# A change to a kernel

A Trainium2 kernel in raw Bass for eight cores. Each change is traced through the code before it is run; then its result is given, and at the end why.

## The inputs

From the reference program:

~~~python
kernel_name = 'mk_dlrm_tower_d1_rec_r8_b6b7fd'
~~~

The reference program's inputs, by name, type and shape, before any split over the cores:

~~~text
dense_ctx: float32 [1024, 16]
ids: int32 [1024, 32]
tbl_0: float32 [1250, 16]
tbl_1: float32 [1000, 16]
tbl_2: float32 [1250, 16]
tbl_3: float32 [12500, 16]
tbl_4: float32 [12500, 16]
tbl_5: float32 [1250, 16]
tbl_6: float32 [12500, 16]
tbl_7: float32 [125000, 16]
tbl_8: float32 [1000, 16]
tbl_9: float32 [12500, 16]
tbl_10: float32 [1000, 16]
tbl_11: float32 [1000, 16]
tbl_12: float32 [12500, 16]
tbl_13: float32 [12500, 16]
tbl_14: float32 [12500, 16]
tbl_15: float32 [1250, 16]
tbl_16: float32 [125000, 16]
tbl_17: float32 [125000, 16]
tbl_18: float32 [12500, 16]
tbl_19: float32 [125000, 16]
tbl_20: float32 [12500, 16]
tbl_21: float32 [1250, 16]
tbl_22: float32 [1250, 16]
tbl_23: float32 [1250, 16]
tbl_24: float32 [1000, 16]
tbl_25: float32 [12500, 16]
tbl_26: float32 [1250, 16]
tbl_27: float32 [12500, 16]
tbl_28: float32 [125000, 16]
tbl_29: float32 [125000, 16]
tbl_30: float32 [125000, 16]
tbl_31: float32 [1250, 16]
W_top1: float32 [272, 512]
b_top1: float32 [512]
W_top2: float32 [512, 256]
b_top2: float32 [256]
W_top3: float32 [256, 1]
L0_rec_W0: float32 [128, 1024]
L0_rec_b0: float32 [128]
L0_rec_W1: float32 [128, 2048]
L0_rec_b1: float32 [128]
L0_rec_W2: float32 [128, 2048]
L0_rec_b2: float32 [128]
~~~

## The kernel

This version passes the check below. Parts that the changes do not touch are left out, as marked.

~~~python
from contextlib import ExitStack
import concourse.bass as bass
from concourse import mybir
F32 = mybir.dt.float32
F32R = mybir.dt.float32r
I32 = mybir.dt.int32
ALU = mybir.AluOpType
ACT = mybir.ActivationFunctionType
AXIS = mybir.AxisListType
CORES = 8
FIELDS, EMB, P = 32, 16, 128
# ... lines 12 to 28 stand in the diff
INSIDE = {"1B": "0C", "1C": "0D", "1D": "0E"}
LAST = MAIN[-1]
# ... lines 31 to 84 stand in the diff
        def sb(name, shape, dt=F32):
            return ctx.enter_context(nc.sbuf_tensor(name, shape, dt))
        def ps(name, shape):
            return ctx.enter_context(nc.psum_tensor(name, shape, F32))
        def sem(name):
            return ctx.enter_context(nc.semaphore(name))
        NS, NN = len(SPLIT), len(NATIVE)
# ... lines 92 to 101 stand in the diff
        zlo = sb("zlo", [P, S_RING, 2 * WIDE], F32R)
        z16 = sb("z16", [96, WIDE])
        z16s = sb("z16s", [96, WIDE], F32R)
        w0 = sb("w0", [P, 4, P])
        w16 = sb("w16", [96, P])
        w16s = sb("w16s", [96, P], F32R)
        w_hi = sb("w_hi", [P, 2, 2 * NS, P], F32R)
        w_lo = sb("w_lo", [P, 2, 2 * NS, P], F32R)
        w_nat = sb("w_nat", [P, 2, 2 * NN, P])
        bias = sb("bias", [P, 3])
        kept = [sb(f"kept_{c}", [P, 2, WIDE]) for c in "ab"]
        zsum = sb("zsum", [P, 2, SAMPLES])
        t3 = sb("t3", [P, 2])
        tb1 = sb("tb1", [P, 4])
        tb2 = sb("tb2", [P, 2])
        a1 = sb("a1", [P, 4, SAMPLES])
        a2 = sb("a2", [P, 2, SAMPLES])
        y_out = sb("y_out", [1, SAMPLES])
        stage = 2 * NS * P
        unused = xrep[1][:, :, :].rearrange("p t n -> p (t n)")
        warm = z_ring[:, Z_RING - 1, 0:P]
        w_stage = [unused[:, 0:stage].rearrange("p (t o) -> p t o", o=P),
                   xrep[0][:, 0:NS, WIDTH[0]:WIDTH[0] + 2 * P]]
# ... lines 125 to 163 stand in the diff
        top_in = sem("top_in")
        rows_made = sem("rows_made")
        rows_in = [sem(f"rows_in_{c}") for c in NAMES.lower()]
# ... lines 167 to 181 stand in the diff
        wlo_ready = sem("wlo_ready")
        z_ready = sem("z_ready")
# ... lines 184 to 186 left out
        pe_done = sem("pe_done")
# ... lines 188 to 196 left out
        a1_dve = sem("a1_dve")
        a2_act = sem("a2_act")
# ... lines 199 to 204 stand in the diff
            return z_ring[:, RING.index((step, i)) % Z_RING, 0:2 * WIDTH[chunk(step)]]
        def slot(step, i):
            return S_ITEMS.index((step, i)) % S_RING
        def hi_of(step, i):
            return zhi[:, slot(step, i), 0:2 * WIDTH[chunk(step)]]
        def lo_of(step, i):
            return zlo[:, slot(step, i), 0:2 * WIDTH[chunk(step)]]
        def before(items, item, n):
# ... lines 213 to 219 stand in the diff
        def low_slot_free(eng, step, i):
            old = before(S_ITEMS, (step, i), S_RING)
            if old:
                eng.wait_ge(pe_done, PE[old[0], f"L{old[1]}"])
        def as_staged(w, n):
            return w[:, n].rearrange("p (t k) o -> p t (k o)", k=2) if n else w[:, n]
        block = ctx.enter_context(nc.Block())
        @block.sync
        def _(sp):
# ... lines 229 to 312 stand in the diff
            sp.wait_ge(out_stored, 16)
        TOP_LOADS = 7
        @block.gpsimd
# ... lines 316 to 322 stand in the diff
                    ).then_inc(rows_in[q], 16)
            def low(step, i):
                pool.wait_ge(hi_ready, HI[step, i])
                low_slot_free(pool, step, i)
                nc.gpsimd.tensor_tensor(lo_of(step, i), z_pair_of(step, i),
                                        hi_of(step, i).bitcast(F32), ALU.subtract).then_inc(lo_pool_ready, 1)
            def sum_part(step):
                q, part = chunk(step), layer(step) - 1
# ... lines 331 to 333 left out
                width = WIDTH[q] // 2
                for n in range(3):
                    nc.gpsimd.tensor_tensor(v[:, 0:width], v[:, 0:width], v[:, width:2 * width],
# ... lines 337 to 343 stand in the diff
            GATHERS_AFTER = {"1A": (0, 8), "2A": (0, 0, 4)}
            SUM_AT = {"2A": "1A", "1B": "2A", "1C": "1B", "2B": "1C", "1D": "2B", "2C": "1D", "1E": "2C",
                      "2D": "1E", "2E": "2D"}
            pool.wait_ge(ids_in, 16)
            nc.gpsimd.tensor_tensor(
                rows[...], ids[:, 0, :], ids[:, 1, :], ALU.add).then_inc(rows_made, 1)
            pool.wait_ge(rows_made, 1)
# ... lines 351 to 357 stand in the diff
                        gathers += GATHERS_AFTER[step][k]
                    if i == RELU_AFTER and step in SUM_AT:
                        sum_part(SUM_AT[step])
            assert gathers == GATHERS
        @block.scalar
# ... lines 363 to 372 stand in the diff
                if old:
                    act.wait_ge(pe_done, PE[old[0], f"H{old[1]}"])
                    low_made(act, *old)
                copy(hi_of(step, i), z_pair_of(step, i)).then_inc(hi_ready, 1)
            def high16(step):
                act.wait_ge(z_ready, Z[step, "16"])
                if chunk(step):
                    act.wait_ge(pe_done, PE["0" + NAMES[chunk(step) - 1], "16"])
                w = WIDTH[chunk(step)]
                copy(z16s[:, 0:w], z16[:, 0:w]).then_inc(hi_ready, 1)
# ... lines 383 to 389 stand in the diff
                        act.wait_ge(sum_pool, SUM["2" + NAMES[c - 2]])
                    nc.scalar.activation(v[:, 1, :], yy[:, :], ACT.Relu,
                                         bias=bias[:, 2:3]).then_inc(y_read, 1)
                    return
                on, off = (up, down) if n == 0 else (down, up)
                to = h[c]
                if n == 0 and h_bank[c] in h_bank[:c]:
                    act.wait_ge(z_ready, Z["2" + NAMES[h_bank.index(h_bank[c])], Z_ORDER[-1]])
                nc.scalar.activation(to[on, :], yy[on, :], ACT.Relu, bias=bias[on, n:n + 1])
                nc.scalar.activation(to[off, :], yy[on, :], ACT.Relu,
                                     bias=bias[on, n:n + 1]).then_inc(h_ready, 1)
                if c >= 2 and n == 0:
# ... lines 402 to 443 stand in the diff
                nc.scalar.activation(a1[:, m, :], top1_bank[m][:, 0:SAMPLES], ACT.Relu,
                                     bias=tb1[:, m:m + 1]).then_inc(a1_act, 1)
            act.wait_ge(top2_done, 1)
            nc.scalar.activation(a2[:, 0, :], top2_bank[0][:, 0:SAMPLES], ACT.Relu,
                                 bias=tb2[:, 0:1]).then_inc(a2_act, 1)
        @block.vector
        def _(dve):
            def slot_free(step, i):
                old = before(RING, (step, i), Z_RING)
                if not old:
                    return
# ... lines 455 to 461 stand in the diff
            def z_pair(step, i):
                c, n = chunk(step), layer(step)
                if i == Z_ORDER[0]:
                    dve.wait_ge(h_ready, H[f"{n - 1}{step[1]}"])
                if n == 1:
                    dve.wait_ge(xrep_in[c % 2][i // 2], 32 * (c // 2 + 1))
                slot_free(step, i)
                nc.vector.tensor_tensor(
                    z_pair_of(step, i).rearrange("p (t n) -> p t n", t=2),
                    xrep[c % 2][:, 2 * i:2 * i + 2, 0:WIDTH[c]],
                    h[c][:, None, :].to_broadcast([P, 2, WIDTH[c]]), ALU.mult).then_inc(z_ready, 1)
            def low(step, i):
                dve.wait_ge(hi_ready, HI[step, i])
# ... lines 475 to 512 stand in the diff
            dve.wait_ge(w0_in, 3 * 16)
            nc.vector.tensor_tensor(w0[...], w0[...], w0m, ALU.add).then_inc(w0_ready, 1)
            dve.wait_ge(w16_in, 3 * 16)
            nc.vector.tensor_tensor(w16[...], w16[...], w16m, ALU.add).then_inc(w0_ready, 1)
            dve.wait_ge(whi_ready, 1)
            dve.wait_ge(w0_ready, 2)
# ... lines 519 to 555 stand in the diff
            for m in (1, 3):
                dve.wait_ge(top1_done, m + 1)
                nc.vector.tensor_scalar(a1[:, m, :], top1_bank[m][:, 0:SAMPLES], tb1[:, m:m + 1], 0.0,
                                        ALU.add, ALU.max).then_inc(a1_dve, 1)
            dve.wait_ge(top2_done, 2)
            nc.vector.tensor_scalar(a2[:, 1, :], top2_bank[1][:, 0:SAMPLES], tb2[:, 1:2], 0.0,
                                    ALU.add, ALU.max).then_inc(a2_dve, 1)
            dve.wait_ge(top3_done, 1)
# ... lines 564 to 598 stand in the diff
                    pe.wait_ge(y_read, Y[old])
            def layer0(step):
                y_free(step)
                yy, width = y_of(step), WIDTH[chunk(step)]
                for i in range(2):
                    pe.wait_ge(z_ready, Z[step, i])
                    for k in range(2):
                        op = nc.tensor.matmul(yy, w0[:, 2 * i + k, :],
                                              z_pair_of(step, i)[:, k * width:(k + 1) * width],
                                              start=(i == 0 and k == 0), stop=False)
                    op.then_inc(pe_done, 1)
                pe.wait_ge(lo_dve_ready, LO_DVE[step, "16"])
                nc.tensor.matmul(yy, w16s[:, :], z16s[:, 0:width], start=False, stop=True).then_inc(pe_done, 1)
# ... lines 612 to 618 stand in the diff
                    terms = [(w_nat[:, n, 2 * at + k, :], z_pair_of(step, i), k) for k in range(2)]
                else:
                    at = SPLIT.index(i)
                    if kind == "H":
                        pe.wait_ge(hi_ready, HI[step, i])
# ... lines 624 to 628 left out
                for t, (w, z, k) in enumerate(terms):
                    op = nc.tensor.matmul(y_of(step), w, z[:, k * width:(k + 1) * width],
                                          start=(first and t == 0),
                                          stop=(final and t == len(terms) - 1))
# ... lines 633 to 655 stand in the diff
                if step == "2A":
                    pe.wait_ge(native_in[1], 16)
                    pe.wait_ge(wlo_ready, 3)
# ... lines 659 to 665 stand in the diff
                        if m == 3:
# ... lines 667 to 680 stand in the diff
                nc.tensor.matmul(top1_bank[m][:, 0:SAMPLES], t1[:, 1, m * P:(m + 1) * P], zsum[:, 1, :],
# ... lines 682 to 700 left out
def kernel(**inputs):
# ... lines 702 to 708 left out
    w0 = a["L0_rec_W0"].reshape(P, FIELDS, FIELDS)
# ... lines 710 to 716 left out
    low = np.arange(16)
# ... lines 718 to 724 left out
    first = np.array([sum(sizes[:f]) for f in range(FIELDS)], np.int32)
# ... lines 726 to 729 left out
    first = laid_out(np.broadcast_to(first, (SAMPLES, FIELDS)))
    ids = [np.stack([laid_out(v), first], axis=1) for v in a["ids"].reshape(CORES, SAMPLES, FIELDS)]
    part = np.arange(P)
    takes = [part, part + 16] + [part + part // FIELDS + 4 * j for j in range(4)]
    select = np.zeros((FIELDS, SLOTS, P), np.float32)
# ... lines 735 to 737 left out
        "eye": np.concatenate([np.tile(np.eye(CHUNK_S[0], dtype=np.float32), (GROUPS[0], 1)),
                               np.repeat(np.eye(GROUPS[0], dtype=np.float32), CHUNK_S[0], axis=0)], axis=1),
        "ident": np.eye(P, dtype=np.float32), "select": select,
        "w0": tiles(w0[:, rows, near]), "w0m": tiles(mirror),
# ... lines 742 to 762 left out
~~~

## The check

Each version is built for the chip and then run in the instruction-level simulator with its race detector on. The run must end, and the outputs must be finite and agree with the reference within bounds. A version can fail by a data race, a semaphore race, a deadlock, NaN or inf, wrong values, a read of memory that it has not written, or a refusal by the build. The simulator fills memory that was never written with NaN and refuses most reads of bytes that still belong to an earlier tile.

## Change 1, to the kernel above

~~~diff
--- before.py
+++ after.py
@@ -12,17 +12,19 @@
 HALF = P // 2
 BATCH = 1024
 SAMPLES = BATCH // CORES
-CHUNK_S = (16, 32, 32, 32, 16)
+CHUNK_S = (4,) * (SAMPLES // 4)
 CHUNKS = len(CHUNK_S)
 START = [sum(CHUNK_S[:c]) for c in range(CHUNKS)]
-WIDTH = [s * EMB for s in CHUNK_S]
-WIDE = max(WIDTH)
 GROUPS = [P // s for s in CHUNK_S]
 PER_GROUP = [FIELDS // g for g in GROUPS]
-GATHER_AT = [sum(PER_GROUP[:c]) for c in range(CHUNKS + 1)]
-GATHERS = GATHER_AT[-1]
+QUAD = CHUNK_S[0]
+GATHERS = CHUNKS
 NAMES = "ABCDE"
-COPIES = P // FIELDS
+SPAN = (16, 32, 32, 32, 16)
+BEGIN = [sum(SPAN[:c]) for c in range(len(SPAN))]
+WIDTH = [s * EMB for s in SPAN]
+WIDE = max(WIDTH)
+GATHER_AT = [b // QUAD for b in BEGIN] + [GATHERS]
 PAIRS = FIELDS // 4
 DENSE, TOP1, TOP2 = 16, 512, 256
 MAIN = ("0A", "1A", "0B", "2A", "1B", "1C", "2B", "1D", "2C", "1E", "2D", "2E")
@@ -31,54 +33,79 @@
 STEPS = tuple(s for m in MAIN for s in (m, INSIDE.get(m)) if s)
 RELU_ORDER = tuple(s for m in MAIN for s in (INSIDE.get(m), m) if s)
 Z_ORDER = (2, 0, 1, 3, 4, 5, 6, 7)
-CUT = {"1B": 3, "1C": 5, "1D": 5}
-class Share:
-    def __init__(self, dve, pe, pool):
-        self.dve, self.pe, self.pool = dve.split(), pe.split(), pool
-        self.dve_lows = tuple(int(x[1:]) for x in self.dve if x[0] == "d")
-        self.split = tuple(i for i in Z_ORDER if i in self.dve_lows + pool)
-        self.native = tuple(i for i in Z_ORDER if i not in self.split)
-    def lows_until(self, i):
-        return sum(x[0] == "d" for x in self.dve[:self.dve.index(f"z{i}") + 2])
-FIRST = Share("z2 z0 z1 z3 d1 z4 z5 z6 d5 z7 d6", "N2 H0 H1 H3 L1 N4 H5 H6 L0 N7 L5 L3 L6", (0, 3))
-FIVE = Share("z2 z0 z1 z3 d1 z4 z5 z6 z7 d6", "N2 H0 H1 H3 L1 N4 L0 H5 H6 L3 N7 L6 L5", (0, 3, 5))
-SIX = Share("z2 z0 z1 z3 d1 z4 z5 z6 z7 d6", "H2 H0 H1 H3 L2 L1 N4 L0 H5 H6 N7 L3 L6 L5", (2, 0, 3, 5))
-SEVEN = Share("z2 z0 z1 z3 d1 z4 z5 z6 d4 z7 d6", "H2 H0 H1 H3 L2 L1 H4 L0 H5 H6 L4 N7 L3 L6 L5",
-              (2, 0, 3, 5))
-SIX_POOL = Share("z2 z0 z1 z3 d1 z4 z5 z6 z7", "H2 H0 H1 H3 L2 L1 N4 L0 H5 H6 N7 L3 L5 L6", (2, 0, 3, 5, 6))
-SHARE = {"1A": FIRST, "2A": FIVE, "1B": SIX, "1C": SIX_POOL, "2B": SIX, "1D": SIX_POOL, "2C": SIX,
-         "1E": FIVE, "2D": SIX, "2E": SEVEN}
-SPLIT = tuple(i for i in range(PAIRS) if any(i in s.split for s in SHARE.values()))
-NATIVE = tuple(i for i in range(PAIRS) if any(i in s.native for s in SHARE.values()))
+DVE_ORDER = {
+    "0A": "sA xA aA qA bA lA w1 sB",
+    "1A": "z2 z0 xB z1 z3 d1 z4 qB z5 z6 aB d5 z7 bB sC d6",
+    "0B": "lB w2",
+    "2A": "z2 z0 xC z1 z3 d1 z4 z5 qC z6 z7 d6",
+    "1B": "z2 aC z0 z1 bC z3 d1 z4 lC z5 z6 sD z7 d6",
+    "1C": "z2 xD z0 z1 qD z3 d1 aD z4 z5 bD z6 lD z7",
+    "2B": "z2 z0 z1 z3 d1 z4 z5 z6 sE z7 d6",
+    "1D": "z2 xE z0 z1 qE z3 d1 aE z4 z5 bE z6 lE z7",
+    "2C": "z2 z0 z1 z3 d1 z4 z5 z6 z7 d6",
+    "1E": "z2 z0 z1 z3 d1 z4 z5 z6 z7 d6",
+    "2D": "z2 z0 z1 z3 d1 z4 z5 z6 z7 d6",
+    "2E": "z2 z0 z1 z3 d1 z4 z5 z6 d4 z7 d6",
+}
+PE_ORDER = {
+    "0A": "eA fA gA tA",
+    "1A": "N2 H0 H1 eB H3 L1 N4 H5 fB H6 L0 N7 gB L5 L3 L6",
+    "0B": "tB",
+    "2A": "N2 H0 H1 eC H3 L1 N4 L0 H5 H6 fC L3 N7 L6 L5",
+    "1B": "H2 H0 gC H1 H3 L2 L1 N4 tC L0 H5 H6 N7 L3 L6 L5",
+    "1C": "H2 H0 eD H1 H3 fD L2 L1 N4 gD L0 H5 H6 tD N7 L3 L5 L6",
+    "2B": "H2 H0 H1 H3 L2 L1 N4 L0 H5 H6 N7 L3 L6 L5",
+    "1D": "H2 H0 eE H1 H3 fE L2 L1 N4 gE L0 H5 H6 tE N7 L3 L5 L6",
+    "2C": "H2 H0 H1 H3 L2 L1 N4 L0 H5 H6 N7 L3 L6 L5",
+    "1E": "N2 H0 H1 H3 L1 N4 L0 H5 H6 L3 N7 L6 L5",
+    "2D": "H2 H0 H1 H3 L2 L1 N4 L0 H5 H6 N7 L3 L6 L5",
+    "2E": "H2 H0 H1 H3 L2 L1 H4 L0 H5 H6 L4 N7 L3 L6 L5",
+}
+ACT_ORDER = {
+    "0A": "xA cA w1 tA r0A xB",
+    "1A": "h0 h1 cB h3 h5 h6 w2",
+    "0B": "tB r1A",
+    "2A": "r0B xC h0 h1 cC h3 h5 h6",
+    "1B": "h2 h0 h1 h3 r2A h5 tC h6 r0C xD",
+    "1C": "h2 h0 cD h1 h3 r1B h5 h6 tD r0D",
+    "2B": "h2 h0 h1 h3 r1C h5 h6 xE",
+    "1D": "h2 h0 cE h1 h3 r2B h5 h6 tE r0E",
+    "2C": "h2 h0 h1 h3 r1D h5 h6",
+    "1E": "h0 h1 h3 r2C h5 h6",
+    "2D": "h2 h0 h1 h3 r1E h5 h6",
+    "2E": "h2 h0 h1 h3 r2D h4 h5 h6 r2E",
+}
+POOL_ORDER = {"1A": (0, 3), "2A": (0, 3, 5), "1B": (2, 0, 3, 5), "1C": (2, 0, 3, 5, 6), "2B": (2, 0, 3, 5),
+              "1D": (2, 0, 3, 5, 6), "2C": (2, 0, 3, 5), "1E": (0, 3, 5), "2D": (2, 0, 3, 5), "2E": (2, 0, 3, 5)}
 RELU_AFTER = 3
 Z_RING, S_RING, Y_BANKS = 8, 5, 3
-WARM_GATHER, WARM_TURNED, WARM_SELECTED, WARM_FIRST, WARM_SECOND = 25, 4, 2, 6, 8
-TURN = {"0A": 1, "1A": 2, "2A": 3, "1C": 4}
-TURN_AFTER = {"1A": "L3", "2A": "H6", "1C": "H5"}
-X4, ROT16, ROT = 0, 1, 2
-SLOTS = 6
 def layer(step):
     return int(step[0])
 def chunk(step):
     return NAMES.index(step[1])
-def in_order(layer0, rest, cut):
-    items = []
-    for s in MAIN:
-        own = [(s, k) for k in (layer0 if layer(s) == 0 else rest(s))]
-        n = cut(s) if s in INSIDE else len(own)
-        items += own[:n] + [(INSIDE[s], k) for k in layer0 if s in INSIDE] + own[n:]
-    return items
-def tally(items):
-    return {item: n + 1 for n, item in enumerate(items)}
-RING = in_order((0, 1), lambda s: Z_ORDER, lambda s: Z_ORDER.index(CUT[s]) + 1)
-S_ITEMS = in_order((), lambda s: SHARE[s].split, lambda s: 0)
-Z = tally(in_order((0, "16", 1), lambda s: Z_ORDER, lambda s: Z_ORDER.index(CUT[s]) + 1))
-PE = tally(in_order((0, 1, "16"), lambda s: SHARE[s].pe, lambda s: SHARE[s].pe.index(f"H{CUT[s]}") + 1))
-HI = tally(in_order(("16",), lambda s: SHARE[s].split, lambda s: SHARE[s].split.index(CUT[s]) + 1))
-LO_DVE = tally(in_order(("16",), lambda s: SHARE[s].dve_lows, lambda s: SHARE[s].lows_until(CUT[s])))
-LO_POOL = tally(in_order((), lambda s: SHARE[s].pool, lambda s: 0))
+def pairs(order, kinds):
+    return [(s, int(word[1:])) if word[1:].isdigit() else ("0" + word[1:], kinds[word[0]])
+            for s in MAIN for word in order[s].split() if word[0] in kinds]
+def tally(named):
+    return {item: n + 1 for n, item in enumerate(named)}
+SPLIT_OF = {s: tuple(int(w[1:]) for w in ACT_ORDER[s].split() if w[0] == "h") for s in MAIN}
+NATIVE_OF = {s: tuple(i for i in Z_ORDER if i not in SPLIT_OF[s]) for s in MAIN if layer(s)}
+SPLIT = tuple(i for i in range(PAIRS) if any(i in SPLIT_OF[s] for s in MAIN))
+NATIVE = tuple(i for i in range(PAIRS) if any(i in NATIVE_OF[s] for s in MAIN if layer(s)))
+RING = pairs(DVE_ORDER, {"z": None, "a": 0, "b": 1})
+Z = tally(pairs(DVE_ORDER, {"z": None, "a": 0, "q": "16", "b": 1}))
+S_ITEMS = pairs(ACT_ORDER, {"h": None})
+HI = tally(pairs(ACT_ORDER, {"h": None, "t": "16"}))
+LO_DVE = tally(pairs(DVE_ORDER, {"d": None, "l": "16"}))
+LO_POOL = tally([(s, i) for s in MAIN if layer(s) for i in POOL_ORDER[s]])
+PE = tally([item for s in MAIN for word in PE_ORDER[s].split() if word[0] in "NHLt"
+            for item in ([("0" + word[1:], k) for k in (0, 1, "16")] if word[0] == "t" else [(s, word)])])
 H = tally([s for s in RELU_ORDER if layer(s) < 2])
 Y = tally(RELU_ORDER)
+WARM_GATHER, WARM_FIRST, WARM_SECOND = 40, 6, 8
+X4, ROT16, ROT = 0, 1, 2
+SLOTS = 6
+SELECTED = {"e": (X4, ROT16), "f": (ROT, ROT + 1), "g": (ROT + 2, ROT + 3)}
 def build(nc, ids_d, table_d, eye_d, ident_d, select_d, w0_d, w0m_d, w16_d, w16m_d, w_split_d, w_native_d, bias_d,
           dense_d, top_w1, top_b1, top_w2, top_b2, top_w3, out_d):
     with ExitStack() as ctx:
@@ -92,10 +119,12 @@
         ids = sb("ids", [P, 2, GATHERS], I32)
         rows = sb("rows", [P, GATHERS], I32)
         gathered = sb("gathered", [P, GATHERS, EMB])
-        eye = sb("eye", [P, CHUNK_S[0] + GROUPS[0]])
-        ident = sb("ident", [P, P])
-        xt = sb("xt", [P, CHUNKS, P])
-        x0 = sb("x0", [P, SLOTS, WIDE])
+        eye = sb("eye", [P, QUAD + FIELDS])
+        early = sb("early", [P, 2, WIDE])
+        rounded = sb("rounded", [P, 2 * WIDE + SLOTS * P], F32R)
+        t2 = sb("t2", [P, 4, TOP2])
+        td = sb("td", [DENSE, TOP1])
+        dense = sb("dense", [DENSE, SAMPLES])
         xrep = [sb(f"xrep_{c}", [P, FIELDS // 2, WIDE]) for c in "ab"]
         z_ring = sb("z_ring", [P, Z_RING, 2 * WIDE])
         zhi = sb("zhi", [P, S_RING, 2 * WIDE], F32R)
@@ -125,39 +154,37 @@
         w0m = unused[:, stage:stage + 4 * P].rearrange("p (j o) -> p j o", j=4)
         w16m = unused[0:96, stage + 4 * P:stage + 5 * P]
         n = stage + 5 * P
-        select_stage = unused[0:FIELDS, n:n + SLOTS * P].rearrange("p (s o) -> p s o", o=P)
-        n += SLOTS * P
-        x = unused[0:FIELDS, n:n + WIDTH[0]]
-        n += WIDTH[0]
-        spread = unused[:, n:n + EMB * FIELDS].rearrange("p (e f) -> p e f", f=FIELDS)
-        top = x0[:, :, :].rearrange("p s n -> p (s n)")
-        n1, n2 = 2 * TOP1, 2 * TOP1 + 4 * TOP2
-        t1 = top[:, 0:n1].rearrange("p (k n) -> p k n", k=2)
-        t2 = top[:, n1:n2].rearrange("p (k n) -> p k n", k=4)
-        td = top[0:DENSE, n2:n2 + TOP1]
-        dense = top[0:DENSE, n2 + TOP1:n2 + TOP1 + SAMPLES]
-        select = zhi[0:FIELDS, 0, 0:SLOTS * P].rearrange("p (s o) -> p s o", o=P)
-        x_hi, x_lo = zhi[0:FIELDS, 1, 0:WIDTH[0]], zlo[0:FIELDS, 1, 0:WIDTH[0]]
-        x_dram = [nc.dram_tensor(f"x_dram_{c}", [2 * FIELDS, WIDTH[c]], F32, kind="Internal").ap()
-                  for c in range(CHUNKS)]
+        select_stage = unused[:, n:n + SLOTS * P]
+        t1 = early[:, :, :]
+        x4, spread = early[:, 0, :], early[:, 1, :]
+        x_hi, x_lo = rounded[:, 0:WIDE], rounded[:, WIDE:2 * WIDE]
+        select = rounded[:, 2 * WIDE:2 * WIDE + SLOTS * P].rearrange("p (s o) -> p s o", o=P)
+        x_dram = [nc.dram_tensor(f"x_dram_{c}", [FIELDS, WIDTH[c]], F32, kind="Internal").ap()
+                  for c in range(len(SPAN))]
         y_all = ps("y", [P, Y_BANKS, WIDE])
         y = [y_all[:, n, :] for n in range(Y_BANKS)]
-        h_all = ps("h", [P, 4, WIDE])
+        h_all = ps("h", [P, 3, WIDE])
         h_bank = (0, 1, 2, 0, 1)
         h = [h_all[:, n, 0:w] for n, w in zip(h_bank, WIDTH)]
-        spare = h_all[:, 3, :]
-        turned = ps("turned", [P, WIDE])
-        selected_pair = [y_all[:, 1:3, 0:WIDTH[0]], h_all[:, 2:4, 0:WIDTH[0]]]
-        selected_slot = [bank[:, 0:WIDTH[0]] for bank in
-                         (h_all[:, 0, :], h_all[:, 1, :], y[1], y[2], h_all[:, 2, :], spare)]
+        picked = ps("picked", [P, 2, WIDE])
+        def bank_of(c, slot):
+            if c == 0:
+                bank = {X4: h_all[:, 1, :], ROT16: h_all[:, 2, :], ROT: picked[:, 0, :], ROT + 1: picked[:, 1, :],
+                        ROT + 2: y[1], ROT + 3: y[2]}[slot]
+            else:
+                bank = picked[:, slot % 2, :]
+            return bank[:, 0:WIDTH[c]]
+        def banks_of(c, i):
+            return (picked if c or i == 0 else y_all[:, 1:3, :])[:, :, 0:WIDTH[c]]
         def y_of(step):
             return y[STEPS.index(step) % Y_BANKS][:, 0:WIDTH[chunk(step)]]
-        top1_bank = [spare, turned[:, :], h[2], y_of("1E")]
+        top1_bank = [picked[:, 0, :], picked[:, 1, :], h[2], y_of("1E")]
         top2_bank = [h[4], h[3]]
         top3_bank = y_of("2D")
         ids_in = sem("ids_in")
         w0_in = sem("w0_in")
         w16_in = sem("w16_in")
+        select_in = sem("select_in")
         bias_in = sem("bias_in")
         split_in = [sem(f"split_in_{n}") for n in (1, 2)]
         native_in = [sem(f"native_in_{n}") for n in (1, 2)]
@@ -167,15 +194,11 @@
         warm_ready = sem("warm_ready")
         select_ready = sem("select_ready")
         spread_ready = sem("spread_ready")
-        turned_ready = sem("turned_ready")
-        x_ready = sem("x_ready")
         x_hi_ready = sem("x_hi_ready")
         x_lo_ready = sem("x_lo_ready")
         selected = sem("selected")
         x4_ready = sem("x4_ready")
-        xt_ready = sem("xt_ready")
         x_stored = sem("x_stored")
-        x0_in = sem("x0_in")
         xrep_in = [[sem(f"xrep_in_{c}{q}") for q in range(4)] for c in "ab"]
         w0_ready = sem("w0_ready")
         whi_ready = sem("whi_ready")
@@ -199,6 +222,8 @@
         a2_dve = sem("a2_dve")
         y_out_ready = sem("y_out_ready")
         out_stored = sem("out_stored")
+        def selection(c, slot):
+            return SLOTS * c + slot + 1
         SUMS = [(s, layer(s) - 1) for s in STEPS if layer(s) and s != LAST]
         SUM = {s: n + 1 for n, (s, _) in enumerate(SUMS)}
         def z_pair_of(step, i):
@@ -213,7 +238,7 @@
             at = items.index(item) - n
             return items[at] if at >= 0 else None
         def low_made(eng, step, i):
-            if i in SHARE[step].pool:
+            if i in POOL_ORDER[step]:
                 eng.wait_ge(lo_pool_ready, LO_POOL[step, i])
             else:
                 eng.wait_ge(lo_dve_ready, LO_DVE[step, i])
@@ -229,84 +254,53 @@
             sp.dma_start(ids[...], ids_d).then_inc(ids_in, 16)
             for to, src in ((eye[...], eye_d), (w0[...], w0_d), (w0m, w0m_d)):
                 sp.dma_start(to, src).then_inc(w0_in, 16)
-            for to, src in ((w16[...], w16_d), (w16m, w16m_d), (select_stage, select_d)):
+            sp.dma_start(select_stage, bass.AP(tensor=select_d.tensor, offset=0,
+                                               ap=[[SLOTS * P, FIELDS], [0, QUAD], [1, SLOTS * P]])
+                         ).then_inc(select_in, 16)
+            for to, src in ((w16[...], w16_d), (w16m, w16m_d)):
                 sp.dma_start(to, src).then_inc(w16_in, 16)
+            sp.wait_ge(rows_in[0], 16 * (GATHER_AT[1] - GATHER_AT[0]))
             sp.dma_start(w_stage[0], w_split_d[:, 0]).then_inc(split_in[0], 16)
-            for to, src in ((bias[...], bias_d), (ident[...], ident_d)):
-                sp.dma_start(to, src).then_inc(bias_in, 16)
-            sp.wait_ge(rows_in[0], 16 * PER_GROUP[0])
-            sp.dma_start(w_stage[1], w_split_d[:, 1].rearrange("p (t k) o -> p t (k o)", k=2)
-                         ).then_inc(split_in[1], 16)
-            def x_rows(q, row, steps):
-                return bass.AP(tensor=x_dram[q].tensor, offset=row * WIDTH[q],
-                               ap=[[step * WIDTH[q], n] for step, n in steps] + [[1, WIDTH[q]]])
+            sp.dma_start(bias[...], bias_d).then_inc(bias_in, 16)
             def replicate(q, n):
                 for j in range(2):
                     sp.dma_start(xrep[q % 2][HALF * j:HALF * (j + 1), 4 * n:4 * n + 4, 0:WIDTH[q]],
-                                 x_rows(q, 8 * n + j, [(0, HALF), (2, 4)])
+                                 bass.AP(tensor=x_dram[q].tensor, offset=(8 * n + j) * WIDTH[q],
+                                         ap=[[0, HALF], [2 * WIDTH[q], 4], [1, WIDTH[q]]])
                                  ).then_inc(xrep_in[q % 2][n], 16)
-            def fetch_first():
-                sp.wait_ge(x_ready, 1)
-                sp.dma_start(x_dram[0][0:FIELDS, :], x).then_inc(x_stored, 16)
-                sp.dma_start(w_nat[:, 0], w_native_d[:, 0]).then_inc(native_in[0], 16)
-                sp.wait_ge(x_stored, 16)
-                for n in (1, 0):
-                    replicate(0, n)
             def store(q):
-                sp.wait_ge(xt_ready, q)
-                for r in range(2):
-                    sp.dma_start(bass.AP(tensor=x_dram[q].tensor, offset=r * FIELDS * WIDTH[q],
-                                         ap=[[CHUNK_S[q], PER_GROUP[q] * EMB],
-                                             [PER_GROUP[q] * WIDTH[q], GROUPS[q]], [1, CHUNK_S[q]]]),
-                                 xt[0:PER_GROUP[q] * EMB, q, :].rearrange("p (j b) -> p j b", j=GROUPS[q])
-                                 ).then_inc(x_stored, 16)
-            def fetch_x0(q):
-                sp.wait_ge(z_ready, Z["0" + NAMES[q - 1], 1])
-                sp.wait_ge(x_stored, 16 + 32 * q)
-                for r in range(COPIES):
-                    part = slice(FIELDS * r, FIELDS * (r + 1))
-                    sp.dma_start(x0[part, X4:ROT, 0:WIDTH[q]], x_rows(q, 0, [(1, FIELDS), (16, 2)])
-                                 ).then_inc(x0_in, 16)
-                    sp.dma_start(x0[part, ROT:SLOTS, 0:WIDTH[q]], x_rows(q, r, [(1, FIELDS), (4, 4)])
-                                 ).then_inc(x0_in, 16)
+                sp.wait_ge(x4_ready, q + 1)
+                sp.dma_start(x_dram[q], x4[0:FIELDS, 0:WIDTH[q]]).then_inc(x_stored, 16)
             def fetch_xrep(q, quarters=(1, 0, 2, 3)):
+                sp.wait_ge(x_stored, 16 * (q + 1))
                 for n in quarters:
                     if q >= 2:
                         sp.wait_ge(z_ready, Z["2" + NAMES[q - 2], 2 * n + 1])
                     replicate(q, n)
-            fetch_first()
-            replicate(0, 2)
+            store(0)
+            sp.dma_start(w_nat[:, 0], w_native_d[:, 0]).then_inc(native_in[0], 16)
+            fetch_xrep(0)
+            sp.dma_start(w_stage[1], w_split_d[:, 1].rearrange("p (t k) o -> p t (k o)", k=2)
+                         ).then_inc(split_in[1], 16)
+            sp.dma_start(w_nat[:, 1], w_native_d[:, 1]).then_inc(native_in[1], 16)
             store(1)
-            replicate(0, 3)
-            fetch_x0(1)
-            sp.dma_start(w_nat[:, 1], w_native_d[:, 1]).then_inc(native_in[1], 16)
-            sp.wait_ge(turned_ready, 1)
-            sp.wait_ge(x_lo_ready, 1)
             sp.wait_ge(w0_ready, 2)
             sp.wait_ge(wlo_ready, 2)
             sp.wait_ge(select_ready, 1)
-            replicate(1, 1)
+            fetch_xrep(1)
             store(2)
-            replicate(1, 0)
-            fetch_x0(2)
-            for n in (2, 3):
-                replicate(1, n)
             sp.wait_ge(wlo_ready, 3)
-            store(3)
-            fetch_xrep(2, (1, 0, 2))
-            fetch_x0(3)
-            fetch_xrep(2, (3,))
-            store(4)
-            fetch_xrep(3, (1, 0))
-            fetch_x0(4)
-            fetch_xrep(3, (2, 3))
+            for q in range(2, len(SPAN)):
+                fetch_xrep(q)
+                if q + 1 < len(SPAN):
+                    store(q + 1)
             sp.wait_ge(z_ready, Z["0" + NAMES[-1], 1])
-            fetch_xrep(4)
+            sp.wait_ge(selected, selection(len(SPAN) - 1, SLOTS - 1))
             sp.dma_start(t1, top_w1[0:2 * P, :].rearrange("(k p) n -> p k n", p=P)
                          ).then_inc(top_in, 16)
-            sp.dma_start(td, top_w1[2 * P:2 * P + DENSE, :]).then_inc(top_in, 16)
-            sp.dma_start(t2, top_w2.rearrange("(k p) n -> p k n", p=P)).then_inc(top_in, 16)
-            for to, src in ((dense, dense_d), (t3[...], top_w3), (tb1[...], top_b1), (tb2[...], top_b2)):
+            sp.dma_start(td[...], top_w1[2 * P:2 * P + DENSE, :]).then_inc(top_in, 16)
+            sp.dma_start(t2[...], top_w2.rearrange("(k p) n -> p k n", p=P)).then_inc(top_in, 16)
+            for to, src in ((dense[...], dense_d), (t3[...], top_w3), (tb1[...], top_b1), (tb2[...], top_b2)):
                 sp.dma_start(to, src).then_inc(top_in, 16)
             sp.wait_ge(y_out_ready, 1)
             sp.dma_start(out_d.rearrange("n a -> a n"), y_out[...]).then_inc(out_stored, 16)
@@ -316,7 +310,7 @@
         def _(pool):
             def gather(first, last):
                 for n in range(first, last):
-                    q = max(c for c in range(CHUNKS) if GATHER_AT[c] <= n)
+                    q = max(c for c in range(len(SPAN)) if GATHER_AT[c] <= n)
                     nc.gpsimd.indirect_dma_start(
                         out=gathered[:, n, :], out_offset=None, in_=table_d,
                         in_offset=bass.IndirectOffsetOnAxis(ap=rows[:, n:n + 1], axis=0),
@@ -337,7 +331,7 @@
                                             ALU.add).then_inc(folded, 1)
                     pool.wait_ge(folded, n0 + n + 1)
                     width //= 2
-                nc.gpsimd.tensor_tensor(zsum[:, part, START[q]:START[q] + CHUNK_S[q]],
+                nc.gpsimd.tensor_tensor(zsum[:, part, BEGIN[q]:BEGIN[q] + SPAN[q]],
                                         v[:, 0:width], v[:, width:2 * width],
                                         ALU.add).then_inc(sum_pool, 1)
             GATHERS_FIRST = 20
@@ -351,7 +345,7 @@
             gather(0, GATHERS_FIRST)
             gathers = GATHERS_FIRST
             for step in MAIN:
-                for k, i in enumerate(SHARE[step].pool if layer(step) else ()):
+                for k, i in enumerate(POOL_ORDER[step] if layer(step) else ()):
                     low(step, i)
                     if step in GATHERS_AFTER:
                         gather(gathers, gathers + GATHERS_AFTER[step][k])
@@ -363,10 +357,21 @@
         def _(act):
             def copy(to, src):
                 return nc.scalar.activation(to, src, ACT.Copy)
-            def turn_out(q):
-                act.wait_ge(turned_ready, q + 1)
-                copy(xt[0:PER_GROUP[q] * EMB, q, :], turned[0:PER_GROUP[q] * EMB, 0:P]
-                     ).then_inc(xt_ready, 1)
+            def high_x(c):
+                w = WIDTH[c]
+                act.wait_ge(spread_ready, c + 1)
+                if c:
+                    act.wait_ge(selected, selection(c - 1, SLOTS - 1))
+                copy(x_hi[:, 0:w], spread[:, 0:w]).then_inc(x_hi_ready, 1)
+            def copy_x(c):
+                act.wait_ge(selected, selection(c, X4))
+                if c:
+                    act.wait_ge(z_ready, Z["0" + NAMES[c - 1], 1])
+                    act.wait_ge(x_stored, 16 * c)
+                copy(x4[:, 0:WIDTH[c]], bank_of(c, X4)).then_inc(x4_ready, 1)
+            def high_weights(n):
+                act.wait_ge(split_in[n], 16)
+                copy(as_staged(w_hi, n), w_stage[n]).then_inc(whi_ready, 1)
             def high(step, i):
                 act.wait_ge(z_ready, Z[step, i])
                 old = before(S_ITEMS, (step, i), S_RING)
@@ -383,7 +388,7 @@
             up, down = slice(HALF, P), slice(0, HALF)
             def relu(step):
                 n, c = layer(step), chunk(step)
-                act.wait_ge(pe_done, PE[step, SHARE[step].pe[-1] if n else "16"])
+                act.wait_ge(pe_done, PE[step, PE_ORDER[step].split()[-1] if n else "16"])
                 yy, v = y_of(step), kept[c % 2][:, :, 0:WIDTH[c]]
                 if n == 2:
                     if c >= 2:
@@ -402,42 +407,27 @@
                     act.wait_ge(sum_pool, SUM["1" + NAMES[c - 2]])
                 nc.scalar.activation(v[off, 0, :], yy[off, :], ACT.Relu,
                                      bias=bias[off, n:n + 1]).then_inc(y_read, 1)
-            act.wait_ge(w16_in, 48)
-            copy(select, select_stage).then_inc(select_ready, 1)
+            act.wait_ge(select_in, 16)
+            copy(rounded[:, 2 * WIDE:], select_stage).then_inc(select_ready, 1)
             act.wait_ge(w0_ready, 2)
             copy(w16s[...], w16[...]).then_inc(whi_ready, 1)
-            act.wait_ge(split_in[0], 16)
-            copy(as_staged(w_hi, 0), w_stage[0]).then_inc(whi_ready, 1)
-            act.wait_ge(turned_ready, 1)
-            copy(x, turned[0:FIELDS, 0:WIDTH[0]]).then_inc(x_ready, 1)
-            act.wait_ge(x_ready, 1)
-            copy(x_hi, x).then_inc(x_hi_ready, 1)
-            act.wait_ge(selected, X4 + 1)
-            copy(x0[:, X4, 0:WIDTH[0]], selected_slot[X4]).then_inc(x4_ready, 1)
-            act.wait_ge(bias_in, 32)
-            high16("0A")
-            act.wait_ge(split_in[1], 16)
-            copy(as_staged(w_hi, 1), w_stage[1]).then_inc(whi_ready, 1)
-            relu("0A")
-            turn_out(TURN["0A"])
-            for step, last in zip(MAIN[1:], MAIN):
-                if layer(step) == 0:
-                    if step in TURN:
-                        turn_out(TURN[step])
-                    high16(step)
-                    relu(last)
-                    continue
-                for i in SHARE[step].split:
-                    high(step, i)
-                    if i == RELU_AFTER and last != "0A":
-                        relu(last)
-                    if step in INSIDE and i == CUT[step]:
-                        high16(INSIDE[step])
-                if step in TURN:
-                    turn_out(TURN[step])
-                if step in INSIDE:
-                    relu(INSIDE[step])
-            relu(LAST)
+            for step in MAIN:
+                for word in ACT_ORDER[step].split():
+                    kind, of = word[0], word[1:]
+                    if kind == "h":
+                        high(step, int(of))
+                    elif kind == "r":
+                        if of == "0A":
+                            act.wait_ge(bias_in, 16)
+                        relu(of)
+                    elif kind == "x":
+                        high_x(NAMES.index(of))
+                    elif kind == "c":
+                        copy_x(NAMES.index(of))
+                    elif kind == "t":
+                        high16("0" + of)
+                    elif kind == "w":
+                        high_weights(int(of) - 1)
             act.wait_ge(top_in, 16 * TOP_LOADS)
             for m in (0, 2):
                 act.wait_ge(top1_done, m + 1)
@@ -455,7 +445,7 @@
                 s, n = old
                 if layer(s) == 0:
                     dve.wait_ge(pe_done, PE[s, n])
-                elif n in SHARE[s].native:
+                elif n in NATIVE_OF[s]:
                     dve.wait_ge(pe_done, PE[s, f"N{n}"])
                 else:
                     low_made(dve, s, n)
@@ -475,38 +465,47 @@
                 low_slot_free(dve, step, i)
                 nc.vector.tensor_tensor(lo_of(step, i), z_pair_of(step, i),
                                         hi_of(step, i).bitcast(F32), ALU.subtract).then_inc(lo_dve_ready, 1)
-            def layer0(step):
-                c = chunk(step)
+            def spread_x(c):
+                n = SPAN[c] // QUAD
+                dve.wait_ge(rows_in[c], 16 * n)
+                if c:
+                    dve.wait_ge(x_hi_ready, c)
+                nc.vector.tensor_tensor(
+                    spread[:, 0:WIDTH[c]].rearrange("p (e n b) -> p e n b", n=n, b=QUAD),
+                    gathered[:, GATHER_AT[c]:GATHER_AT[c + 1], :].rearrange("p n e -> p e n")[:, :, :, None]
+                    .to_broadcast([P, EMB, n, QUAD]),
+                    eye[:, None, None, 0:QUAD].to_broadcast([P, EMB, n, QUAD]), ALU.mult
+                ).then_inc(spread_ready, 1)
+            def low_x(c):
                 w = WIDTH[c]
-                x4 = x0[:, X4:X4 + 1, 0:w]
-                shifted16 = x0[0:96, ROT16, 0:w]
-                shifted = [x0[:, n:n + 2, 0:w] for n in (ROT, ROT + 2)]
+                dve.wait_ge(x_hi_ready, c + 1)
                 if c:
-                    dve.wait_ge(x0_in, 16 * 2 * COPIES * c)
-                else:
-                    shifted16, shifted = selected_slot[ROT16][0:96, :], selected_pair
-                    dve.wait_ge(x4_ready, 1)
-                def pair(i):
-                    if c == 0:
-                        dve.wait_ge(selected, 3 * i + 3)
-                    slot_free(step, i)
-                    nc.vector.tensor_tensor(
-                        z_pair_of(step, i).rearrange("p (t n) -> p t n", t=2), shifted[i],
-                        x4.to_broadcast([P, 2, w]), ALU.mult).then_inc(z_ready, 1)
-                pair(0)
-                if c == 0:
-                    dve.wait_ge(selected, 4)
-                else:
+                    dve.wait_ge(selected, selection(c - 1, SLOTS - 1))
+                nc.vector.tensor_tensor(x_lo[:, 0:w], spread[:, 0:w], x_hi[:, 0:w].bitcast(F32),
+                                        ALU.subtract).then_inc(x_lo_ready, 1)
+            def pair0(c, i):
+                step, w = "0" + NAMES[c], WIDTH[c]
+                dve.wait_ge(x4_ready, c + 1)
+                dve.wait_ge(selected, selection(c, ROT + 2 * i + 1))
+                slot_free(step, i)
+                nc.vector.tensor_tensor(
+                    z_pair_of(step, i).rearrange("p (t n) -> p t n", t=2), banks_of(c, i),
+                    x4[:, None, 0:w].to_broadcast([P, 2, w]), ALU.mult).then_inc(z_ready, 1)
+            def short0(c):
+                w = WIDTH[c]
+                dve.wait_ge(x4_ready, c + 1)
+                dve.wait_ge(selected, selection(c, ROT16))
+                if c:
                     dve.wait_ge(lo_dve_ready, LO_DVE["0" + NAMES[c - 1], "16"])
-                nc.vector.tensor_tensor(z16[:, 0:w], shifted16, x0[0:96, X4, 0:w], ALU.mult
+                nc.vector.tensor_tensor(z16[:, 0:w], bank_of(c, ROT16)[0:96, :], x4[0:96, 0:w], ALU.mult
                                         ).then_inc(z_ready, 1)
-                pair(1)
             def low16(step):
                 dve.wait_ge(hi_ready, HI[step, "16"])
                 mid, w = slice(FIELDS, HALF), WIDTH[chunk(step)]
                 nc.vector.tensor_tensor(z16s[mid, 0:w], z16[mid, 0:w], z16s[mid, 0:w].bitcast(F32),
                                         ALU.subtract).then_inc(lo_dve_ready, 1)
             def w_low(n):
+                dve.wait_ge(whi_ready, n + 2)
                 nc.vector.tensor_tensor(as_staged(w_lo, n), w_stage[n], as_staged(w_hi, n).bitcast(F32),
                                         ALU.subtract).then_inc(wlo_ready, 1)
             nc.vector.memset(warm, 0.0).then_inc(warm_ready, 1)
@@ -519,37 +518,30 @@
             third = slice(HALF, 96)
             nc.vector.tensor_tensor(w16s[third, :], w16[third, :], w16s[third, :].bitcast(F32),
                                     ALU.subtract).then_inc(wlo_ready, 1)
-            dve.wait_ge(rows_in[0], 16 * PER_GROUP[0])
-            j, k = GROUPS[0], PER_GROUP[0]
-            nc.vector.tensor_tensor(
-                spread.rearrange("p e (j k) -> p e j k", j=j),
-                gathered[:, 0:k, :].rearrange("p k e -> p e k")[:, :, None, :].to_broadcast([P, EMB, j, k]),
-                eye[:, None, CHUNK_S[0]:, None].to_broadcast([P, EMB, j, k]), ALU.mult
-            ).then_inc(spread_ready, 1)
-            dve.wait_ge(x_hi_ready, 1)
-            nc.vector.tensor_tensor(x_lo, x, x_hi.bitcast(F32), ALU.subtract).then_inc(x_lo_ready, 1)
-            layer0("0A")
-            low16("0A")
-            dve.wait_ge(whi_ready, 2)
-            w_low(0)
-            for step in MAIN[1:]:
-                if layer(step) == 0:
-                    if step == "0B":
-                        dve.wait_ge(whi_ready, 3)
-                        w_low(1)
-                    layer0(step)
-                    low16(step)
-                    continue
-                for item, earlier in zip(SHARE[step].dve, (None,) + tuple(SHARE[step].dve)):
-                    (z_pair if item[0] == "z" else low)(step, int(item[1:]))
-                    if step in INSIDE:
-                        if item == f"z{CUT[step]}":
-                            layer0(INSIDE[step])
-                        if earlier == f"z{CUT[step]}":
-                            low16(INSIDE[step])
+            for step in MAIN:
+                for word in DVE_ORDER[step].split():
+                    kind, of = word[0], word[1:]
+                    if kind == "z":
+                        z_pair(step, int(of))
+                    elif kind == "d":
+                        low(step, int(of))
+                    elif kind == "s":
+                        spread_x(NAMES.index(of))
+                    elif kind == "x":
+                        low_x(NAMES.index(of))
+                    elif kind == "a":
+                        pair0(NAMES.index(of), 0)
+                    elif kind == "q":
+                        short0(NAMES.index(of))
+                    elif kind == "b":
+                        pair0(NAMES.index(of), 1)
+                    elif kind == "l":
+                        low16("0" + of)
+                    elif kind == "w":
+                        w_low(int(of) - 1)
             dve.wait_ge(y_read, Y[LAST])
-            q = CHUNKS - 1
-            nc.vector.tensor_reduce(zsum[:, 1, START[q]:START[q] + CHUNK_S[q]],
+            q = len(SPAN) - 1
+            nc.vector.tensor_reduce(zsum[:, 1, BEGIN[q]:BEGIN[q] + SPAN[q]],
                                     kept[q % 2][:, 1, 0:WIDTH[q]].rearrange("p (e b) -> p b e", e=EMB),
                                     AXIS.X, ALU.add).then_inc(sum_dve, 1)
             dve.wait_ge(top_in, 16 * TOP_LOADS)
@@ -564,35 +556,25 @@
             nc.vector.tensor_copy(y_out[...], top3_bank[0:1, 0:SAMPLES]).then_inc(y_out_ready, 1)
         @block.tensor
         def _(pe):
-            def turn_first():
-                pe.wait_ge(spread_ready, 1)
-                for e in range(EMB):
-                    op = nc.tensor.matmul(turned[0:FIELDS, e * CHUNK_S[0]:(e + 1) * CHUNK_S[0]],
-                                          spread[:, e, :], eye[:, 0:CHUNK_S[0]], start=True, stop=True)
-                op.then_inc(turned_ready, 1)
-            def select_x():
-                pe.wait_ge(x_hi_ready, 1)
-                for slots in (X4, ROT, ROT + 1), (ROT16, ROT + 2, ROT + 3):
-                    for n in slots:
-                        nc.tensor.matmul(selected_slot[n], select[:, n, :], x_hi,
-                                         start=True, stop=False)
-                    pe.wait_ge(x_lo_ready, 1)
-                    for n in slots:
-                        nc.tensor.matmul(selected_slot[n], select[:, n, :], x_lo,
-                                         start=False, stop=True).then_inc(selected, 1)
+            def select_x(c, kind):
+                w = WIDTH[c]
+                pe.wait_ge(x_hi_ready, c + 1)
+                if c and kind == "e":
+                    pe.wait_ge(z_ready, Z["0" + NAMES[c - 1], 1])
+                elif c and kind == "f":
+                    pe.wait_ge(x4_ready, c + 1)
+                    pe.wait_ge(z_ready, Z["0" + NAMES[c], "16"])
+                elif c:
+                    pe.wait_ge(z_ready, Z["0" + NAMES[c], 0])
+                for n in SELECTED[kind]:
+                    nc.tensor.matmul(bank_of(c, n), select[:, n, :], x_hi[:, 0:w], start=True, stop=False)
+                pe.wait_ge(x_lo_ready, c + 1)
+                for n in SELECTED[kind]:
+                    nc.tensor.matmul(bank_of(c, n), select[:, n, :], x_lo[:, 0:w], start=False, stop=True
+                                     ).then_inc(selected, 1)
             def keep_warm(n, bank=y[0], operand=warm):
                 for _ in range(n):
                     nc.tensor.matmul(bank[:, 0:P], operand, operand, start=True, stop=True)
-            def turn(q):
-                if q > 1:
-                    pe.wait_ge(xt_ready, q - 1)
-                else:
-                    pe.wait_ge(x_ready, 1)
-                pe.wait_ge(rows_in[q], 16 * PER_GROUP[q])
-                nc.tensor.matmul(turned[0:PER_GROUP[q] * EMB, 0:P],
-                                 gathered[:, GATHER_AT[q]:GATHER_AT[q + 1], :].rearrange("p k e -> p (k e)"),
-                                 ident[:, :], start=True, stop=True, is_transpose=True
-                                 ).then_inc(turned_ready, 1)
             def y_free(step):
                 old = before(STEPS, step, Y_BANKS)
                 if old:
@@ -612,7 +594,8 @@
             def item_of(step, item):
                 kind, i = item[0], int(item[1:])
                 n, width = layer(step) - 1, WIDTH[chunk(step)]
-                first, final = item == SHARE[step].pe[0], item == SHARE[step].pe[-1]
+                own = [x for x in PE_ORDER[step].split() if x[0] in "NHL"]
+                first, final = item == own[0], item == own[-1]
                 if kind == "N":
                     pe.wait_ge(z_ready, Z[step, i])
                     at = NATIVE.index(i)
@@ -633,23 +616,18 @@
                 op.then_inc(pe_done, 1)
             pe.wait_ge(warm_ready, 1)
             keep_warm(WARM_GATHER)
-            pe.wait_ge(w0_in, 3 * 16)
-            turn_first()
             pe.wait_ge(select_ready, 1)
-            keep_warm(WARM_TURNED)
-            select_x()
-            keep_warm(WARM_SELECTED)
+            for kind in "efg":
+                select_x(0, kind)
             pe.wait_ge(w0_ready, 2)
             pe.wait_ge(wlo_ready, 1)
             layer0("0A")
-            pe.wait_ge(bias_in, 32)
-            keep_warm(WARM_FIRST, y[1], ident[:, :])
-            turn(TURN["0A"])
+            keep_warm(WARM_FIRST, y[1], w0[:, 0, :])
             pe.wait_ge(native_in[0], 16)
             pe.wait_ge(wlo_ready, 2)
             for step in MAIN[1:]:
                 if layer(step) == 0:
-                    keep_warm(WARM_SECOND, y_of(step), ident[:, :])
+                    keep_warm(WARM_SECOND, y_of(step), w0[:, 0, :])
                     layer0(step)
                     continue
                 y_free(step)
@@ -659,7 +637,7 @@
                 if step == LAST:
                     pe.wait_ge(top_in, 16 * TOP_LOADS)
                     pe.wait_ge(sum_pool, SUM["1E"])
-                    pe.wait_ge(xt_ready, CHUNKS - 1)
+                    pe.wait_ge(z_ready, Z["0" + NAMES[-1], 1])
                     pe.wait_ge(z_ready, Z["2C", Z_ORDER[-1]])
                     for m in range(4):
                         out = slice(m * P, (m + 1) * P)
@@ -667,14 +645,15 @@
                             pe.wait_ge(y_read, Y["1E"])
                         nc.tensor.matmul(top1_bank[m][:, 0:SAMPLES], t1[:, 0, out], zsum[:, 0, :],
                                          start=True, stop=False)
-                        nc.tensor.matmul(top1_bank[m][:, 0:SAMPLES], td[:, out], dense,
+                        nc.tensor.matmul(top1_bank[m][:, 0:SAMPLES], td[:, out], dense[...],
                                          start=False, stop=False)
-                for item in SHARE[step].pe:
-                    item_of(step, item)
-                    if step in TURN and item == TURN_AFTER[step]:
-                        turn(TURN[step])
-                    if step in INSIDE and item == f"H{CUT[step]}":
-                        layer0(INSIDE[step])
+                for word in PE_ORDER[step].split():
+                    if word[0] in "efg":
+                        select_x(NAMES.index(word[1:]), word[0])
+                    elif word[0] == "t":
+                        layer0("0" + word[1:])
+                    else:
+                        item_of(step, word)
             pe.wait_ge(sum_pool, SUM["2D"])
             pe.wait_ge(sum_dve, 1)
             for m in range(4):
~~~

### Trace

1. The diff, hunk by hunk.
- Constants: `CHUNK_S` becomes thirty-two 4s, so `GATHERS` = 32. `SPAN` takes over the widths (256, 512, 512, 512, 256) and `GATHER_AT` = 0, 4, 12, 20, 28, 32.
- Schedules: `Share`, `CUT` and `TURN` go. `DVE_ORDER`, `PE_ORDER`, `ACT_ORDER` and `POOL_ORDER` come, with tallies built from them.
- SBUF: `ident`, `xt` and `x0` go. `early`, `rounded`, `t2`, `td` and `dense` come, and `eye` grows. `select_stage` covers 128 partitions; `t1`, `x4` and `spread` lie in `early`.
- PSUM: `h` shrinks to 3 banks, `turned` goes, `picked` has 2 banks; `bank_of` and `banks_of` choose.
- Semaphores: `select_in` comes; `turned_ready`, `x_ready`, `xt_ready` and `x0_in` go.
- SP: a broadcast load of `select_d`, `store` from `x4`, `fetch_xrep` per span, moved top loads.
- Pool: `zsum` slices by `BEGIN`, gathers by span.
- ACT: `high_x`, `copy_x` and `high_weights`, driven by words.
- DVE: `spread_x`, `low_x`, `pair0` and `short0`, driven by words.
- PE: `select_x` per chunk; turns removed; warm-up uses `w0`.

2. PSUM space. `y` is 3 banks of 512 fp32, `h` 3, `picked` 2: eight banks, 16 KiB per partition, which the Trainium skill gives as the whole of PSUM. Every `ps` call is printed, so this fits exactly.

3. SBUF space. Does the exchange of buffers fit? Removed per partition: old `eye` 24*4 = 96, `ident` 512, `xt` 5*128*4 = 2560, `x0` 6*512*4 = 12288; in all 15456. Added: `eye` 36*4 = 144, `early` 2*512*4 = 4096, `rounded` (1024+768)*4 = 7168, `t2` 4*256*4 = 4096, `td` 2048, `dense` 512; in all 18064. Growth is 2608 bytes. Shapes of fewer partitions still reserve their bytes on all 128, so `td`, `dense`, `z16` and `y_out` count in full.

4. The unchanged tensors. `NS`: the `h` words name 0, 1, 2, 3, 5, 6, and 4 in `2E`, so 7. `NN`: `1A` leaves 2, 4, 7, so 3. Both equal the old values.
- `ids` 256, `rows` 128, `gathered` 32*16*4 = 2048: 2432.
- `xrep` 2*16*512*4 = 65536: 67968.
- `z_ring` 8*1024*4 = 32768: 100736.
- `zhi` and `zlo` 20480 each: 141696.
- `z16`, `z16s` 2048 each: 145792.
- `w0` 2048, `w16` 512, `w16s` 512: 148864.
- `w_hi`, `w_lo` 2*14*128*4 = 14336 each: 177536.
- `w_nat` 2*6*128*4 = 6144: 183680.
- `kept` 2*4096: 191872.
- `zsum` 1024, `a1` 2048, `a2` 1024, `y_out` 512: 196480.
- `bias` 12, `t3` 8, `tb1` 16, `tb2` 8: 196524.

5. The totals. Before: 196524 + 15456 = 211980. After: 196524 + 18064 = 214588. The Trainium skill's SBUF page gives 224 KiB active less 16 KiB of DMA-descriptor scratch, about 208 KiB = 212992 bytes. The old kernel is 1012 under; the new one is 1596 over. All `sb` calls lie in one `ExitStack`, so none is freed before another is taken. Padding could only raise the sum. Allocation should be refused, unless the omitted lines that make `nc` shrink the scratch, which is not shown.

6. The new `select_d` load. The destination `select_stage` is `unused[:, n:n + SLOTS * P]`, shape [128, 768]. The source AP is `[[SLOTS * P, FIELDS], [0, QUAD], [1, SLOTS * P]]`, shape [32, 4, 768]. Element counts agree at 98304, dimension counts do not. Other loads here match dimension by dimension, as `replicate` does with [64, 4, W] on both sides. Whether the builder refuses this is not stated by the Trainium skill, so it stays a second, weaker build risk. If accepted, row p holds field p//4, and `eye[:, 0:QUAD]`, tiled, is 1 where b = p mod 4; the contraction over 128 partitions then selects one value per column e, n, b.

7. Aliases of `early`. `t1` overwrites `x4` and `spread`. SP first waits `Z["0E", 1]`, the last DVE read of `x4`, and `selection(4, 5)`, which follows `x_lo_ready` and so the last read of `spread`. The DRAM store's read of `x4` ends at `x_stored` 80, waited in `fetch_xrep(4)`. Closed by those three waits.

8. `picked`, chunk B. `eB` writes bank 0 (`X4`) and bank 1 (`ROT16`) after `Z["0A", 1]`, so the DVE reads for A are over. ACT copies bank 0 after `selected` 7 while PE may still write bank 1: different banks, no collision. `fB` waits `x4_ready` 2 and `Z["0B", "16"]`; `gB` waits `Z["0B", 0]`; `eC` waits `Z["0B", 1]`. Each reuse follows its reader. For A, `g` uses `y[1]`, `y[2]`, and the later warm-up into `y[1]` follows `layer0("0A")`, which waited for z item 1.

9. Deadlock in `1A`? DVE `qB` needs ACT `cB`, which needs `eB`, after `H1`; `z1` precedes `qB`. PE `fB` needs `qB`; DVE `aB` needs `fB`; `gB` needs `aB` and sits after `N7`, whose `z7` follows `aB`. DVE `bB` comes after `z7`. `L5` follows `gB`, and `d5` precedes `z7`. No cycle. In `1D`, `cE` needs `x_stored` 64, from `store(3)`, issued after `fetch_xrep(2)`, which needs only z items of `2A`, earlier on DVE.

10. `x_hi`, `x_lo` reuse. `high_x(c)` and `low_x(c)` both wait `selection(c - 1, SLOTS - 1)`, PE's last read. `spread_x(c)` waits `x_hi_ready` c, and the DVE `low_x(c-1)` that also reads `spread` is earlier on its in-order queue, with `selected`-gated `pair0` calls between. `w_stage[0]` in `xrep[1]` is kept until `wlo_ready` 2, which SP waits before `replicate(1, ...)`. These hold.

11. Weighing. Synchronization in the printed lines looks sound. The SBUF total goes from 1012 bytes under 208 KiB to 1596 over, which stops the build on every schedule; the unequal DMA shapes point the same way. The forecast is a build refusal for lack of SBUF space, with an unseen allocator setting as the main doubt.

Verdict before the run: the build refuses it (chance of passing: 27 in 100).

### Result

The version was refused by the build.

~~~text
AssertionError: ran out of SBUF while allocating tensor a1 (dt.float32[128, 4, 128]); need 2048B, have 1752B (base=227592, top=229344)
  line 735, in kernel: build(nc, ap["ids"], ap["table"], ap["eye"], ap["ident"],
  line 146, in build: a1 = sb("a1", [P, 4, SAMPLES])
  line 113, in sb: return ctx.enter_context(nc.sbuf_tensor(name, shape, dt))
~~~

## Trying a fix

Step 5 found this overrun. `a1` needs 2048 bytes and 1752 remain; with `a2` and `y_out` the shortfall is at least 1832. Moving `t2` (4096) into columns 256:512 of `xrep[0]` cures it: chunk E leaves them unused, and `fetch_xrep(4)` awaits their last reader, `Z["2C", 7]`, before the top loads.

~~~diff
--- before.py
+++ after.py
@@ -123,5 +123,4 @@
         early = sb("early", [P, 2, WIDE])
         rounded = sb("rounded", [P, 2 * WIDE + SLOTS * P], F32R)
-        t2 = sb("t2", [P, 4, TOP2])
         td = sb("td", [DENSE, TOP1])
         dense = sb("dense", [DENSE, SAMPLES])
@@ -157,4 +156,5 @@
         select_stage = unused[:, n:n + SLOTS * P]
         t1 = early[:, :, :]
+        t2 = xrep[0][:, 0:4, WIDTH[-1]:WIDTH[-1] + TOP2]
         x4, spread = early[:, 0, :], early[:, 1, :]
         x_hi, x_lo = rounded[:, 0:WIDE], rounded[:, WIDE:2 * WIDE]
@@ -300,5 +300,5 @@
                          ).then_inc(top_in, 16)
             sp.dma_start(td[...], top_w1[2 * P:2 * P + DENSE, :]).then_inc(top_in, 16)
-            sp.dma_start(t2[...], top_w2.rearrange("(k p) n -> p k n", p=P)).then_inc(top_in, 16)
+            sp.dma_start(t2, top_w2.rearrange("(k p) n -> p k n", p=P)).then_inc(top_in, 16)
             for to, src in ((dense[...], dense_d), (t3[...], top_w3), (tb1[...], top_b1), (tb2[...], top_b2)):
                 sp.dma_start(to, src).then_inc(top_in, 16)
~~~

The patch frees 4096 bytes against a shortfall of at least 1832, so about 2200 stay free. The view keeps shape [128, 4, 256], and chunk E reads only columns 0:256, so no new wait is needed. The main risk is a fault that the allocation stop hid: the `select_d` load pairs [128, 768] with [32, 4, 768], or a wait in the new word schedules is missing. Chance of passing: 66 in 100.

The patched version deadlocked.

~~~text
DeadlockException: Deadlock detected!
simulate(): machine quiescent with 37 timeline(s) still parked — deadlock:
  core 0 I-1203: parked on DeviceAcquire { device: Engine { engine: PE, component: WAIT_STAGE }, role: OTHER, parts: DeviceParts { mask: 65535, mode: 0 } }
  core 0 I-1203: parked on SemWait { wait: SyncWait { sync_type: semaphore, id: 119, ant_name: Some("x_hi_ready"), wait_mode: sem_ge_imm, wait_value: Some(1), wait_reg: None }, receive_overhead_ns: 29 }
  core 0 I-1204: parked on DeviceAcquire { device: Engine { engine: PE, component: WAIT_STAGE }, role: OTHER, parts: DeviceParts { mask: 65535, mode: 0 } }
  core 0 I-1206: parked on DeviceAcquire { device: Engine { engine: PE, component: WAIT_STAGE }, role: OTHER, parts: DeviceParts { mask: 65535, mode: 0 } }
[cut]
~~~

### A second try, on top of the first

The allocation fault is gone; a deadlock that it hid now shows. The printed part, cut after four entries, has PE parked on `x_hi_ready` 1. ACT makes it in `high_x(0)` after `spread_ready` 1 and, earlier, `w0_ready` 2. DVE makes both, yet first waits `w16_in` for `3 * 16`. The change moved the select load to `select_in`, so `w16_in` ends at 32. The wait must drop to `2 * 16`. A second cycle waits behind it in `1B`: DVE runs `z4 lC z5`, and `lC` waits the `hi_ready` count of `tC`, but ACT runs `h5 tC`, and `h5` needs `z5`. Moving `tC` before `h5` breaks it. `tC` itself needs only `qC` from `2A` and the end of `0B`, both already earlier.

~~~diff
--- before.py
+++ after.py
@@ -67,5 +67,5 @@
     "0B": "tB r1A",
     "2A": "r0B xC h0 h1 cC h3 h5 h6",
-    "1B": "h2 h0 h1 h3 r2A h5 tC h6 r0C xD",
+    "1B": "h2 h0 h1 h3 r2A tC h5 h6 r0C xD",
     "1C": "h2 h0 cD h1 h3 r1B h5 h6 tD r0D",
     "2B": "h2 h0 h1 h3 r1C h5 h6 xE",
@@ -512,5 +512,5 @@
             dve.wait_ge(w0_in, 3 * 16)
             nc.vector.tensor_tensor(w0[...], w0[...], w0m, ALU.add).then_inc(w0_ready, 1)
-            dve.wait_ge(w16_in, 3 * 16)
+            dve.wait_ge(w16_in, 2 * 16)
             nc.vector.tensor_tensor(w16[...], w16[...], w16m, ALU.add).then_inc(w0_ready, 1)
             dve.wait_ge(whi_ready, 1)
~~~

With 32 counted, both `w16` loads have landed and DVE can reach `spread_x(0)`. `HI` is tallied from `ACT_ORDER`, so its counts follow the move of `tC`. Going through the other steps word by word shows no further cycle: in `1C` and `1D` the `t` word follows `h6` and the `l` word follows `z6`. The remaining risk is a race or wrong values, either in the broadcast select load or in lines left out. Chance of passing: 77 in 100.

The patched version passed the check.

The run confirms both patches, with their three repairs, together: the build accepts the layout, and the run ends without a race and with values in bounds; nothing was run on a chip. The patch cures the faults. The printed part of the deadlock message shows only PE; that DVE stood at `w16_in` is read from the code. The `1B` cycle was read from the code too and not tested alone. On ACT, `h5` and `h6` of `1B` now come after `tC`. Placing `lC` after `z5` in `DVE_ORDER` would also break that cycle.

## Why change 1 failed

Tensors that are open together must fit in a partition's active bytes less the descriptor scratch, by the Trainium skill's SBUF page. Before the change the top weights shared `x0`, which left a small margin.

A wait can pass only if its count is reachable: `w16_in` carried three loads before. In-order engines also must not wait on each other in a ring. In the old `1B`, ACT ran `high16` right after pair 3's high part and `relu`, ahead of pair 5.

On a chip. The build refuses this version, so no program exists and nothing reaches a chip.

The trace in hindsight. The forecast was right, by the right cause; steps 3 to 5 decided it.

Step 5, "the new one is 1596 over": the message's base and top, with `a2` and `y_out` still to come, make it at least 1832. How the other 236 bytes divide between padding and other reserved bytes is not shown.

Step 9, "needs only z items of `2A`": `fetch_xrep(2)` also waits `x_stored` 48. That closes no cycle.

Step 11, "Synchronization in the printed lines looks sound": it was not. The first try's run hung on the `w16_in` count, and the code holds a second cycle in `1B`. Step 9 traced `1A` and part of `1D`, and never the start-up waits or `1B`.

Step 11, "the unequal DMA shapes point the same way": the patched version keeps that load and passes, so step 6's doubt is settled. The scratch doubt is settled as well: the refusal came.

To carry over. When a change swaps SBUF buffers in a nearly full kernel, add every tensor in bytes, with padding, against the capacity left after the scratch. When a load moves to another semaphore, check every wait still counting it. When engines follow word lists, trace every step's lists against each other.
